# Release of the shared PSUM bank for the spread inverse sums, in a hand-synchronised two-branch cross-attention kernel

A Trainium2 kernel in raw Bass, reviewed for correctness before it was run.

## The reference

~~~python
import numpy as np
import jax
import jax.numpy as jnp
def _softmax(x, axis=-1):
    return jax.nn.softmax(x, axis=axis)
def _gelu(x):
    return jax.nn.gelu(x, approximate=True)
def _silu(x):
    return jax.nn.silu(x)
def _sigmoid(x):
    return jax.nn.sigmoid(x)
def _layernorm(x, axis=-1, eps=1e-05):
    m = jnp.mean(x, axis=axis, keepdims=True)
    v = jnp.var(x, axis=axis, keepdims=True)
    return (x - m) / jnp.sqrt(v + eps)
def _scatter_add(tgt, idx, src, axis=0):
    return tgt.at[idx].add(src)
def _segment_sum(src, seg, n):
    return jax.ops.segment_sum(src, seg, n)
kernel_name = 'mk_xattn_seq_d1_seqx_r2_e184a8'
def setup_inputs(seed: int=0):
    np.random.seed(seed)
    _w = jnp.asarray
    def _rec_inputs():
        import jax
        import jax.numpy as jnp
        _rk = jax.random.key(seed)
        x = -0.0001108 + 0.9999 * jax.random.normal(jax.random.fold_in(_rk, 1), (2, 2048, 640), jnp.float32)
        _lenS = 2048 - jax.random.randint(jax.random.fold_in(_rk, 7), (2,), 0, max(1, 2048 // 4) + 1, jnp.int32)
        _lenS2 = 154 - jax.random.randint(jax.random.fold_in(_rk, 8), (2,), 0, max(1, 154 // 4) + 1, jnp.int32)
        _ctx_2048P = jax.random.normal(jax.random.fold_in(_rk, 11), (2, 16, 1024), jnp.float32)
        _ctx_2048c = jax.random.dirichlet(jax.random.fold_in(_rk, 511), 0.3 * jnp.ones((16,), jnp.float32), (2, 154))
        _ctx_2048t = jnp.einsum('bsk,bkd->bsd', _ctx_2048c, _ctx_2048P)
        _ctx_2048t = _ctx_2048t * jax.lax.rsqrt(jnp.mean(jnp.square(_ctx_2048t)) + 1e-12) * 0.953939
        ctx_2048 = -0.000395056 + 1.00006 * (_ctx_2048t + 0.3 * jax.random.normal(jax.random.fold_in(_rk, 611), (2, 154, 1024), jnp.float32))
        return (x, ctx_2048)
    x, ctx_2048 = _rec_inputs()
    def _L0_xattn_setup():
        import jax, jax.numpy as jnp
        import numpy as np
        NUM_HEADS = 20
        TEXT_LEN = 77
        IP_SCALE = 1.0
        def _attend(q, k, v, sm_scale):
            scores = jnp.einsum('bhsd,bhld->bhsl', q, k) * sm_scale
            probs = jax.nn.softmax(scores, axis=-1)
            return jnp.einsum('bhsl,bhld->bhsd', probs, v)
        def _split_heads(x, h):
            b, s, c = x.shape
            return x.reshape(b, s, h, c // h).transpose(0, 2, 1, 3)
        def _merge_heads(x):
            b, h, s, d = x.shape
            return x.transpose(0, 2, 1, 3).reshape(b, s, h * d)
        key = jax.random.key(seed)
        ks = jax.random.split(key, 8)
        B, S, C, CC, L = (8, 2048, 640, 1024, TEXT_LEN + 4)
        sd_q = 1.0 / np.sqrt(C)
        sd_kv = 1.0 / np.sqrt(CC)
        return {'hidden_states': jax.random.normal(ks[0], (B, S, C), jnp.float32), 'encoder_hidden_states': jax.random.normal(ks[1], (B, L, CC), jnp.float32), 'Wq': jax.random.normal(ks[2], (C, C), jnp.float32) * sd_q, 'Wk': jax.random.normal(ks[3], (C, CC), jnp.float32) * sd_kv, 'Wv': jax.random.normal(ks[4], (C, CC), jnp.float32) * sd_kv, 'Wk_ip': jax.random.normal(ks[5], (C, CC), jnp.float32) * sd_kv, 'Wv_ip': jax.random.normal(ks[6], (C, CC), jnp.float32) * sd_kv, 'Wo': jax.random.normal(ks[7], (C, C), jnp.float32) * sd_q, 'bo': jnp.zeros((C,), jnp.float32)}
    _L0_xattn_all = _L0_xattn_setup()
    _L0_xattn_in = {k: v for k, v in _L0_xattn_all.items() if k in ('Wq', 'Wk', 'Wv', 'Wk_ip', 'Wv_ip', 'Wo', 'bo')}
    del _L0_xattn_all
    return {'x': x, 'ctx_2048': ctx_2048, 'L0_xattn_Wq': _L0_xattn_in['Wq'], 'L0_xattn_Wk': _L0_xattn_in['Wk'], 'L0_xattn_Wv': _L0_xattn_in['Wv'], 'L0_xattn_Wk_ip': _L0_xattn_in['Wk_ip'], 'L0_xattn_Wv_ip': _L0_xattn_in['Wv_ip'], 'L0_xattn_Wo': _L0_xattn_in['Wo'], 'L0_xattn_bo': _L0_xattn_in['bo']}
def reference(x, ctx_2048, L0_xattn_Wq, L0_xattn_Wk, L0_xattn_Wv, L0_xattn_Wk_ip, L0_xattn_Wv_ip, L0_xattn_Wo, L0_xattn_bo):
    import jax
    import jax.numpy as jnp
    def _L0_xattn_ref(hidden_states, encoder_hidden_states, Wq, Wk, Wv, Wk_ip, Wv_ip, Wo, bo):
        import jax, jax.numpy as jnp
        import numpy as np
        NUM_HEADS = 20
        TEXT_LEN = 77
        IP_SCALE = 1.0
        def _attend(q, k, v, sm_scale):
            scores = jnp.einsum('bhsd,bhld->bhsl', q, k) * sm_scale
            probs = jax.nn.softmax(scores, axis=-1)
            return jnp.einsum('bhsl,bhld->bhsd', probs, v)
        def _split_heads(x, h):
            b, s, c = x.shape
            return x.reshape(b, s, h, c // h).transpose(0, 2, 1, 3)
        def _merge_heads(x):
            b, h, s, d = x.shape
            return x.transpose(0, 2, 1, 3).reshape(b, s, h * d)
        residual = hidden_states
        B, S, C = hidden_states.shape
        H = NUM_HEADS
        D = C // H
        sm_scale = 1.0 / jnp.sqrt(jnp.asarray(D, hidden_states.dtype))
        text = encoder_hidden_states[:, :TEXT_LEN, :]
        ip = encoder_hidden_states[:, TEXT_LEN:, :]
        q = _split_heads(hidden_states @ Wq.T, H)
        k = _split_heads(text @ Wk.T, H)
        v = _split_heads(text @ Wv.T, H)
        out_text = _merge_heads(_attend(q, k, v, sm_scale))
        k_ip = _split_heads(ip @ Wk_ip.T, H)
        v_ip = _split_heads(ip @ Wv_ip.T, H)
        out_ip = _merge_heads(_attend(q, k_ip, v_ip, sm_scale))
        out = out_text + IP_SCALE * out_ip
        out = out @ Wo.T + bo
        return out + residual
    x = _L0_xattn_ref(x, ctx_2048, L0_xattn_Wq, L0_xattn_Wk, L0_xattn_Wv, L0_xattn_Wk_ip, L0_xattn_Wv_ip, L0_xattn_Wo, L0_xattn_bo)
    return x
_drawn_inputs = setup_inputs
def setup_inputs(seed=0):
    import zlib
    import numpy as np
    out = dict(_drawn_inputs(seed))
    spreads = {'L0_xattn_bo': (0.0, 0.1)}
    factors = {}
    for name, (base, spread) in spreads.items():
        noise = np.random.default_rng([zlib.crc32(name.encode()), seed]).standard_normal(out[name].shape)
        drawn = base * np.exp(spread * noise) if base else spread * noise
        out[name] = jnp.asarray(drawn.astype(out[name].dtype))
    for name, factor in factors.items():
        out[name] = (out[name] * factor).astype(out[name].dtype)
    return out
~~~

## The kernel before

This version deadlocked:

~~~text
DeadlockException: Deadlock detected!
simulate(): machine quiescent with 44 timeline(s) still parked — deadlock:
  core 0 I-1819: parked on SemWait { wait: SyncWait { sync_type: semaphore, id: 176, ant_name: Some("out_ready"), wait_mode: sem_ge_imm, wait_value: Some(70), wait_reg: None }, receive_overhead_ns: 8 }
  core 0 I-1821: parked on DeviceAcquire { device: Engine { engine: Activation, component: WAIT_STAGE }, role: OTHER, parts: DeviceParts { mask: 65535, mode: 0 } }
  core 0 I-2711: parked on SemWait { wait: SyncWait { sync_type: semaphore, id: 175, ant_name: Some("inv_spread"), wait_mode: sem_ge_imm, wait_value: Some(75), wait_reg: None }, receive_overhead_ns: 11 }
  core 0 I-478: parked on SemWait { wait: SyncWait { sync_type: semaphore, id: 179, ant_name: Some("y_added"), wait_mode: sem_ge_imm, wait_value: Some(70), wait_reg: None }, receive_overhead_ns: 0 }
  core 0 I-5624: parked on DeviceAcquire { device: Engine { engine: PE, component: WAIT_STAGE }, role: OTHER, parts: DeviceParts { mask: 65535, mode: 0 } }
  core 0 I-5624: parked on SemWait { wait: SyncWait { sync_type: semaphore, id: 166, ant_name: Some("max_read"), wait_mode: sem_ge_imm, wait_value: Some(404), wait_reg: None }, receive_overhead_ns: 29 }
  core 0 I-5625: parked on DeviceAcquire { device: Engine { engine: PE, component: WAIT_STAGE }, role: OTHER, parts: DeviceParts { mask: 65535, mode: 0 } }
[cut]
~~~

Parts that the change does not touch are left out, as marked.

~~~python
from contextlib import ExitStack
import numpy as np
import concourse.bass as bass
from concourse import mybir
ACT = mybir.ActivationFunctionType
ALU = mybir.AluOpType
AXIS = mybir.AxisListType
F32 = mybir.dt.float32
F32R = mybir.dt.float32r
P = 128
BATCHES, SEQ, C, CTX_C = 2, 2048, 640, 1024
HEADS, KEYS, BRANCHES = 20, 77, 2
D = C // HEADS
SCALE = float(np.float32(1.0) / np.sqrt(np.float32(D)))
GROUP = P // D
GROUPS = C // P
CTX_CHUNKS = CTX_C // P
N = 256
SUB = N // P
TILES = BATCHES * SEQ // N
STEPS = TILES // BATCHES
UNITS = TILES * GROUPS
BLK = BRANCHES * KEYS
SHIFT_ROW = 3 * D
STACK = SHIFT_ROW + BRANCHES
PASSES = 3
STEPS_OF_PRODUCT = PASSES * GROUPS
MAX_ITEMS = GROUP + 1
SPREAD_LAG = 5
OUT_LAG = 10
HALF = D // 2
WARM_UP = 7
PIECES = [(0, 1), (1, 2), (2, 4), (4, 6), (6, 8)]
DMA = 16
class Unit:
# ... lines 36 to 49 left out
    def uses_of_slot(self, scale=1):
        return self.t * (GROUPS * BATCHES // 2 * scale) + (self.c // 2 + 1) * scale
    def exists(self):
        return not self.fixed or 0 <= self.t < STEPS
def wait(eng, sem, value):
    if not isinstance(value, int) or value > 0:
        eng.wait_ge(sem, value)
def build(nc, x_d, ctx_d, wq_d, wk_d, wv_d, wo_d, bo_d, out_d):
    with ExitStack() as stack:
        def sbuf(name, shape, dt=F32, scope=stack):
            return scope.enter_context(nc.sbuf_tensor(name, shape, dt))
        def psum(name):
            return stack.enter_context(nc.psum_tensor(name, [P, 512], F32))
        def sem(name):
            return stack.enter_context(nc.semaphore(name))
# ... lines 65 to 137 left out
        first_max_ready = sem("first_max_ready")
        max_read = sem("max_read")
        max_in = [sem(f"max_in{s}") for s in range(2)]
        b_ready, b_drained = sem("b_ready"), sem("b_drained")
# ... lines 142 to 155 left out
        INV_STEPS = 3
        K_ITEMS = BRANCHES * GROUPS
# ... lines 158 to 163 left out
        LAST = Unit(STEPS - 1, GROUPS)
        last_out = [x_ps, pv_ps, x_ps, pv_ps, x_ps, *a_ps, *b_ps, q_ps]
        LAST_CHUNKS = [LAST.plus(m) for m in range(-GROUPS, GROUPS)]
# ... lines 167 to 178 left out
        def _(sp):
# ... lines 180 to 200 left out
            def maxima(u):
                wait(sp, max_read, u.number(MAX_ITEMS, MAX_ITEMS))
                sp.dma_start(q_stack[SHIFT_ROW:STACK, u.slot].bitcast(F32),
                             max_rows[:, u.slot, :].bitcast(F32)).then_inc(max_in[u.slot], DMA)
# ... lines 205 to 216 left out
            def emit(u):
                ahead = u.tile_plus(2)
                if u.plus(1).exists():
                    maxima(u.plus(1))
                if u.plus(2).exists():
                    third_block(u.plus(2))
                if u.plus(-OUT_LAG).exists():
                    store(u.plus(-OUT_LAG))
                if u.plus(GROUPS - OUT_LAG).exists():
                    load_residual(u.plus(GROUPS - OUT_LAG))
                if u.g == 2 and ahead.exists():
                    wait(sp, x_lo_done, u.tile(1, 2))
# ... lines 229 to 239 left out
        def _(pool):
# ... lines 241 to 256 left out
            def split_x(u):
                wait(pool, x_hi_done, u.tile(1, 1))
# ... lines 259 to 269 left out
            def add_residual(c):
                wait(pool, y_done, c.number(1, 1))
                wait(pool, res_loaded[c.g], c.tile(DMA, DMA))
                nc.gpsimd.tensor_tensor(res[:, c.g, :], y[:, c.slot, :], res[:, c.g, :], ALU.add).then_inc(y_added, 1)
            def emit(u):
                ahead, norm, chunk = u.tile_plus(1), u.plus(-SPREAD_LAG), u.plus(-OUT_LAG)
                if norm.plus(-1).exists():
                    attn_low(norm.plus(-1))
                if norm.exists():
                    add_branches(norm)
                if u.g == 1 and ahead.exists() and not (u.fixed and u.number() == 1):
                    split_x(ahead)
                if chunk.exists():
                    add_residual(chunk)
            split_x(Unit(0, 0))
# ... lines 285 to 294 left out
        def _(act):
# ... lines 296 to 312 left out
            def keep_pv(u):
                wait(act, pv_ready, u.number(1, 1))
                wait(act, scaled_done, u.number(1, 1 - SPREAD_LAG))
                nc.scalar.activation(pv_sb[:, u.g, :], pv_ps[:], ACT.Copy).then_inc(pv_drained, 1)
            def split_x(u):
                wait(act, x_loaded, u.tile(DMA, DMA))
                wait(act, q_acc, u.number(1, -GROUPS))
                nc.scalar.activation(x_hi[:, u.batch], x_raw[:], ACT.Copy).then_inc(x_hi_done, 1)
            def keep_sums(u):
                wait(act, pv_ready, u.number(1, GROUPS))
                wait(act, inv_done, u.tile(INV_STEPS))
# ... lines 324 to 330 left out
            def emit(u):
                before, ahead, nxt = u.tile_plus(-1), u.tile_plus(2), u.plus(2)
                norm, chunk = u.plus(-1 - SPREAD_LAG), u.plus(-OUT_LAG)
                if u.plus(-1).exists():
                    keep_pv(u.plus(-1))
                if u.g == 0 and before.exists():
                    keep_sums(before)
                if norm.exists():
                    attn_high(norm)
                for j in range(GROUP):
                    exp(u, j)
                if nxt.exists():
                    q_high(nxt)
                    q_top(nxt)
                if chunk.exists():
                    add_bias(chunk)
                if u.g == GROUPS - 1 and ahead.exists():
                    split_x(ahead)
                if u.fixed and u.number() == 0:
# ... lines 350 to 417 left out
        def _(dve):
# ... lines 419 to 434 left out
            def max_piece(u, j, bank):
                if not (u.fixed and u.number() == 0):
                    wait(dve, max_ready, u.number(1, 1))
                nc.vector.tensor_reduce(row_max[:, u.slot, :, j, :].rearrange("p r s -> p s r"),
                                        bank[:, 0:SUB * BLK].rearrange("p (s r n) -> p s r n", s=SUB, r=BRANCHES),
                                        AXIS.X, ALU.max).then_inc(max_read, 1)
            def max_turned(u):
                wait(dve, max_turned_over, u.number(1, 1))
                wait(dve, max_in[u.slot], u.uses_of_slot(DMA) - DMA)
                nc.vector.tensor_copy(max_rows[:, u.slot, :],
                                      a_ps[0][0:BRANCHES * SUB * GROUP, 0:P]).then_inc(max_read, 1)
            def invert_sums(u):
                wait(dve, sums_kept, u.tile(1, 1))
                nc.vector.reciprocal(inv[:], inv[:]).then_inc(inv_done, 1)
                wait(dve, inv_spread, u.number())
                wait(dve, inv_done, u.tile(INV_STEPS, 1))
                nc.vector.tensor_copy(inv_hi[:], inv[:]).then_inc(inv_done, 1)
                wait(dve, inv_done, u.tile(INV_STEPS, 2))
                nc.vector.scalar_tensor_tensor(out=inv_parts[:], in0=inv_hi[:].bitcast(F32), scalar=low_rows[:],
                                               in1=inv[:], op0=ALU.mult, op1=ALU.add).then_inc(inv_done, 1)
            def normalise(u, bank=a_ps[1]):
                wait(dve, inv_spread, u.number(1, 1))
                wait(dve, pv_drained, u.number(1, 1))
                wait(dve, attn_lo_done, u.number(1, -1))
                nc.vector.tensor_tensor(scaled[:, u.slot, :], bank[:], pv_sb[:, u.g, :],
                                        ALU.mult).then_inc(scaled_done, 1)
            def finish_last(n):
                c = LAST_CHUNKS[n]
                dve.wait_ge(out_ready, c.number(1, 1))
                if c.number() < LAST.number():
                    dve.wait_ge(res_loaded[c.g], c.tile(DMA, DMA))
                nc.vector.scalar_tensor_tensor(out=last_place(c), in0=last_out[n][:, 0:N], scalar=bo[:, c.g:c.g + 1],
                                               in1=last_place(c), op0=ALU.add, op1=ALU.add).then_inc(last_added, 1)
            def emit(u):
                norm, nxt = u.plus(-SPREAD_LAG), u.plus(1)
                if nxt.exists():
                    if not (u.fixed and u.number() == 0):
                        for j in range(GROUP):
                            max_piece(nxt, j, max_banks[j])
                    max_turned(nxt)
                if norm.exists() and u.g != 0:
                    normalise(norm)
                if u.g == 0 and u.tile_plus(-1).exists():
                    invert_sums(u.tile_plus(-1))
                if norm.exists() and u.g == 0:
                    normalise(norm)
                if u.plus(2).exists():
                    q_low(u.plus(2))
                if u.fixed and u.number() in range(GROUPS):
                    weight_low(wo_hi[:, u.g], wo_raw[:, u.g], wo_lo[:, u.g], wo_hi_done, u.g + 1, wo_lo_done)
            def keys_low(item):
                br, g = divmod(item, GROUPS)
                dve.wait_ge(k_hi_done, item + 1)
                for j in range(GROUP):
                    rows = slice(j * D, (j + 1) * D)
                    done = nc.vector.scalar_tensor_tensor(
                        out=k_stack[2 * D:3 * D, br, g * GROUP + j],
                        in0=k_banks[br][g % 2][rows, group_cols(g)].rearrange("p (b n) -> p b n", b=BATCHES),
                        scalar=SCALE, in1=k_heads[rows, g, :, br, :].bitcast(F32), op0=ALU.mult, op1=ALU.subtract)
                done.then_inc(k_lo_done, 1)
            def keys_second(item):
                br, g = divmod(item, GROUPS)
                for j in range(GROUP):
                    nc.vector.tensor_copy(k_stack[D:2 * D, br, g * GROUP + j],
                                          k_heads[j * D:(j + 1) * D, g, :, br, :].bitcast(F32)).then_inc(k_copied[1], 1)
            def keep_v(br):
                dve.wait_ge(v_acc, br + 1)
                nc.vector.tensor_copy(v_chan[br][:, 1::2],
                                      v_banks[br][1][:, 0:2 * BATCHES * KEYS].rearrange("p (g n) -> p g n", g=2)
                                      ).then_inc(v_kept[1], 1)
            def place_v(item):
                br, g = divmod(item, GROUPS)
                dve.wait_ge(v_turned, item + 1)
                nc.vector.tensor_copy(v[0:KEYS, br, :, g * P:(g + 1) * P],
                                      turn_banks[item % 3][0:KEYS, 0:BATCHES * P].rearrange("p (b c) -> p b c", b=BATCHES)
                                      ).then_inc(v_done[1], 1)
            text_items, ip_items = range(GROUPS), range(GROUPS, K_ITEMS)
            for item in text_items:
                keys_low(item)
            for item in text_items:
                keys_second(item)
            for item in ip_items:
                keys_low(item)
            weight_low(wq_hi[:], wq_raw[:], wq_lo[:], wq_hi_done, 1, wq_lo_done)
            for item in ip_items:
                keys_second(item)
            keep_v(0)
            q_low(Unit(0, 0))
            nc.vector.memset(probs[64:P], 0.0).then_inc(probs_zeroed, 1)
            for j in range(GROUP):
                dve.wait_ge(first_max_ready, j // 2 + 1)
                max_piece(Unit(0, 0), j, a_ps[j % 2])
            dve.wait_ge(v_zeroed, 1)
            max_turned(Unit(0, 0))
            for item in range(1, GROUPS, 2):
                place_v(item)
            keep_v(1)
            place_v(GROUPS)
            q_low(Unit(0, 1))
            for item in range(GROUPS + 2, K_ITEMS, 2):
                place_v(item)
            for j in range(GROUP):
                max_piece(Unit(0, 1), j, max_banks[j])
            dve.wait_ge(bo_loaded, DMA)
            dve.wait_ge(low_rows_done, 1)
            emit.engine = dve
            stages(emit)
            invert_sums(LAST)
            finish_last(0)
            normalise(LAST, sum_ps)
            for n in (1, 2):
                finish_last(n)
            for g in (1, 2, 3):
                normalise(LAST.plus(g), sum_ps)
                if g + 2 < GROUPS:
                    finish_last(g + 2)
            normalise(LAST.plus(4), sum_ps)
            for n in range(GROUPS, 2 * GROUPS):
                finish_last(n)
        @block.tensor
        def _(pe):
            LAST_CHUNK = PASSES * (GROUPS - 1)
            def product_step(n, out, hi, lo, moving_hi, moving_lo):
                kind, k = divmod(n, GROUPS - 1) if n < LAST_CHUNK else (n - LAST_CHUNK, GROUPS - 1)
                return nc.tensor.matmul(out, (lo if kind == 1 else hi)(k), (moving_lo if kind == 2 else moving_hi)(k),
                                        start=(n == 0), stop=(n == STEPS_OF_PRODUCT - 1), skip_group_check=True)
            def project_q(u, first=0, end=STEPS_OF_PRODUCT):
                if not u.exists():
                    return
                cols = slice(u.g * P, (u.g + 1) * P)
                if first == 0:
                    if u.g == 0:
                        wait(pe, x_lo_done, u.tile(1, 1))
                    wait(pe, q_low_done, u.number())
                for n in range(first, end):
                    done = product_step(n, q_ps[:, 0:N], lambda k: wq_hi[:, k, cols], lambda k: wq_lo[:, k, cols],
                                        lambda k: x_hi[:, u.batch, k, :], lambda k: x_lo[:, u.batch, k, :])
                if end == STEPS_OF_PRODUCT:
                    done.then_inc(q_acc, 1)
            def max_matmuls(u, heads, banks):
                for sub in range(SUB):
                    for j, bank in zip(heads, banks):
                        rows = slice(j * D, (j + 1) * D)
                        done = nc.tensor.matmul(bank[:, sub * BLK:(sub + 1) * BLK],
                                                q_hi[rows, u.slot, sub * P:(sub + 1) * P],
                                                k_heads[rows, u.g, u.batch].rearrange("p r n -> p (r n)"),
                                                start=True, stop=True, skip_group_check=True)
                return done
            def max_scores(u):
                wait(pe, q_hi_done, u.number(1, 1))
                wait(pe, max_read, u.number(MAX_ITEMS))
                wait(pe, scaled_done, u.number(1, -1 - SPREAD_LAG))
                max_matmuls(u, range(GROUP), max_banks).then_inc(max_ready, 1)
            def turn_maxima(u):
                wait(pe, max_read, u.number(MAX_ITEMS, GROUP))
                nc.tensor.transpose(a_ps[0][0:BRANCHES * SUB * GROUP, 0:P],
                                    row_max[:, u.slot].rearrange("p r j s -> p (r j s)"), ident[:]
                                    ).then_inc(max_turned_over, 1)
            def scores(u, j):
                if j == 0:
                    wait(pe, q_low_done, u.number(1, 1))
                    wait(pe, q_third[u.slot], u.uses_of_slot(DMA))
                    wait(pe, max_in[u.slot], u.uses_of_slot(DMA))
                if j < 2 and u.plus(1).exists():
                    wait(pe, max_read, u.number(MAX_ITEMS, MAX_ITEMS + j + 1))
                wait(pe, b_drained, u.number(GROUP, j - 1))
                for br in range(BRANCHES):
                    done = nc.tensor.matmul(b_ps[j % 2][0:KEYS, br * N:(br + 1) * N],
                                            k_stack[0:STACK, br, u.g * GROUP + j, u.batch, :],
                                            q_stack[0:STACK, u.slot, j, :], start=True, stop=True)
                done.then_inc(b_ready, 1)
            def row_sums(u):
                wait(pe, b_drained, u.number(GROUP, GROUP))
                if u.g == 0:
                    wait(pe, sums_kept, u.tile())
                if u.fixed and u.number() == 0:
                    for n in range(2):
                        pe.wait_ge(v_done[n], K_ITEMS // 2)
                for br in range(BRANCHES):
                    c = BRANCHES * u.g + br
                    first = c == 0
                    for j in range(GROUP):
                        nc.tensor.matmul(sum_ps[j * D:(j + 1) * D, 0:N],
                                         sum_first[:] if first else sum_one[:, D - 1 - c:2 * D - 1 - c],
                                         probs[:, j, br * N:(br + 1) * N], start=first,
                                         stop=(c == BRANCHES * GROUPS - 1), skip_group_check=True)
            def weigh_values(u):
                wait(pe, pv_drained, u.number())
                for br in range(BRANCHES):
                    for j in range(GROUP):
                        h = u.g * GROUP + j
                        done = nc.tensor.matmul(pv_ps[j * D:(j + 1) * D, br * N:(br + 1) * N],
                                                v[:, br, u.batch, h * D:(h + 1) * D],
                                                probs[:, j, br * N:(br + 1) * N], start=True, stop=True)
                done.then_inc(pv_ready, 1)
            def spread_matmuls(u, bank):
                for br in range(BRANCHES):
                    sel = spread[:, BRANCHES * u.g + br].rearrange("p j d -> p (j d)")
                    done = nc.tensor.matmul(bank[:, br * N:(br + 1) * N], sel, inv_parts[:], start=True, stop=True)
                done.then_inc(inv_spread, 1)
            def spread_inverse(u):
                if u.g == 0:
                    wait(pe, inv_done, u.tile(INV_STEPS, INV_STEPS))
                wait(pe, scaled_done, u.number())
                wait(pe, max_read, u.number(MAX_ITEMS, (SPREAD_LAG + 1) * MAX_ITEMS + GROUP))
                spread_matmuls(u, a_ps[1])
            def project_out(c):
                wait(pe, y_done, c.number())
                out_chunk(c, x_ps)
            def out_chunk(c, bank):
                cols = slice(c.g * P, (c.g + 1) * P)
                for n in range(STEPS_OF_PRODUCT):
                    if c.g == 0 and n == 0:
                        wait(pe, attn_hi_done, c.number(1, GROUPS - 1))
                    if c.g == 0 and n == 2 * (GROUPS - 1):
                        wait(pe, attn_lo_done, c.number(1, GROUPS - 1))
                    if c.g == 0 and n == LAST_CHUNK:
                        wait(pe, attn_hi_done, c.number(1, GROUPS))
                    if c.g == 0 and n == STEPS_OF_PRODUCT - 1:
                        wait(pe, attn_lo_done, c.number(1, GROUPS))
                    done = product_step(n, bank[:, 0:N], lambda k: wo_hi[:, k, cols], lambda k: wo_lo[:, k, cols],
                                        lambda k: attn_hi[:, c.batch, k, :], lambda k: attn_lo[:, c.batch, k, :])
                done.then_inc(out_ready, 1)
            def end_last_tiles():
                def spread_last(g):
                    if g == 0:
                        pe.wait_ge(inv_done, LAST.tile(INV_STEPS, INV_STEPS))
                    else:
                        pe.wait_ge(scaled_done, LAST.number(1, g))
                    spread_matmuls(LAST.plus(g), sum_ps)
                def grow(k):
                    pe.wait_ge(attn_hi_done, LAST.number(1, k + 1))
                    chunks = [(bank[:, 0:N], slice(m * P, (m + 1) * P)) for m, bank in enumerate(last_out[GROUPS:])]
                    for out, cols in chunks:
                        for w in (wo_hi, wo_lo):
                            nc.tensor.matmul(out, w[:, k, cols], attn_hi[:, LAST.batch, k, :],
                                             start=(k == 0 and w is wo_hi), stop=False, skip_group_check=True)
                    pe.wait_ge(attn_lo_done, LAST.number(1, k + 1))
                    for out, cols in chunks:
                        done = nc.tensor.matmul(out, wo_hi[:, k, cols], attn_lo[:, LAST.batch, k, :], start=False,
                                                stop=(k == GROUPS - 1), skip_group_check=True)
                        if k == GROUPS - 1:
                            done.then_inc(out_ready, 1)
                def chunk(n):
                    if n == 0:
                        pe.wait_ge(scaled_done, LAST.number())
                    elif n == 1:
                        pe.wait_ge(pv_drained, UNITS)
                    else:
                        pe.wait_ge(last_added, n - 1)
                    out_chunk(LAST_CHUNKS[n], last_out[n])
                chunk(0)
                chunk(1)
                spread_last(0)
                chunk(2)
                spread_last(1)
                chunk(3)
                spread_last(2)
                grow(0)
                chunk(4)
                spread_last(3)
                grow(1)
                spread_last(4)
                for k in range(2, GROUPS):
                    grow(k)
            def emit(u):
                nxt, norm, chunk = u.plus(1), u.plus(-SPREAD_LAG), u.plus(-OUT_LAG)
                project_q(u.plus(2), 0, 5)
                scores(u, 0)
                project_q(u.plus(2), 5, 8)
                scores(u, 1)
                project_q(u.plus(2), 8, 12)
                scores(u, 2)
                project_q(u.plus(2), 12)
                scores(u, 3)
                if nxt.exists():
                    turn_maxima(nxt)
                if norm.exists():
                    spread_inverse(norm)
                if chunk.exists():
                    project_out(chunk)
                row_sums(u)
                weigh_values(u)
                if u.plus(2).exists():
                    max_scores(u.plus(2))
                if u.fixed and u.number() == OUT_LAG - 1:
                    pe.wait_ge(wo_lo_done, GROUPS)
            def project_ctx(banks, weights_loaded, br, chunks, done_sem):
                w = stage[br][:].rearrange("p (k c) -> p k c", k=CTX_CHUNKS)
                for k in chunks:
                    for n, (first, _) in enumerate(PIECES):
                        if k == first:
                            pe.wait_ge(ctx_loaded[br][n], DMA)
                            pe.wait_ge(weights_loaded[br][n], DMA)
                    for g in range(GROUPS):
                        done = nc.tensor.matmul(banks[g % 2][:, group_cols(g)], w[:, k, g * P:(g + 1) * P],
                                                ctx[:, br, k].rearrange("p b n -> p (b n)"), start=(k == 0 and g < 2),
                                                stop=(k == CTX_CHUNKS - 1), skip_group_check=True)
                    if k == CTX_CHUNKS - 1:
                        done.then_inc(done_sem, 1)
            def turn_v(item):
                br, g = divmod(item, GROUPS)
                pe.wait_ge(v_kept[g % 2], br + 1)
                if item >= 3:
                    pe.wait_ge(v_done[(item - 3) % 2], (item - 3) // 2 + 1)
                for b in range(BATCHES):
                    done = nc.tensor.transpose(turn_banks[item % 3][0:KEYS, b * P:(b + 1) * P],
                                               v_chan[br][:, g, b * KEYS:(b + 1) * KEYS], ident[:])
                done.then_inc(v_turned, 1)
            pe.wait_ge(consts, 2)
            for _ in range(WARM_UP):
                nc.tensor.matmul(x_ps[:, 0:P], ident[:], ident[:], start=True, stop=True)
            for br in range(BRANCHES):
                project_ctx(k_banks[br], wk_loaded, br, range(CTX_CHUNKS), k_acc)
            project_ctx(v_banks[0], wv_loaded, 0, range(CTX_CHUNKS), v_acc)
            pe.wait_ge(k_lo_done, K_ITEMS)
            pe.wait_ge(consts, 10)
            first = Unit(0, 0)
            def project_ip_values(first_chunk, end):
                project_ctx(v_banks[1], wv_loaded, 1, range(first_chunk, end), v_acc)
            project_ip_values(0, 1)
            pe.wait_ge(wq_lo_done, 1)
            project_q(first)
            project_ip_values(1, 4)
            wait(pe, q_hi_done, 1)
            max_matmuls(first, (0, 1), a_ps).then_inc(first_max_ready, 1)
            project_ip_values(4, 5)
            wait(pe, max_read, 2)
            max_matmuls(first, (2, 3), a_ps).then_inc(first_max_ready, 1)
            project_ip_values(5, 6)
            turn_maxima(first)
            turn_v(0)
            turn_v(1)
            project_ip_values(6, 7)
            for item in range(2, GROUPS):
                turn_v(item)
            project_ip_values(7, CTX_CHUNKS)
            project_q(first.plus(1))
            for item in range(GROUPS, K_ITEMS):
                turn_v(item)
            pe.wait_ge(max_read, MAX_ITEMS)
            wait(pe, q_hi_done, 2)
            max_matmuls(first.plus(1), range(GROUP), max_banks).then_inc(max_ready, 2)
            for n in range(2):
                pe.wait_ge(k_copied[n], K_ITEMS * GROUP)
            pe.wait_ge(rows_picked, BRANCHES)
            emit.engine = pe
            stages(emit)
            end_last_tiles()
def kernel(x, ctx_2048, L0_xattn_Wq, L0_xattn_Wk, L0_xattn_Wv, L0_xattn_Wk_ip, L0_xattn_Wv_ip, L0_xattn_Wo, L0_xattn_bo):
    import concourse.bacc as bacc
    from concourse.bass_utils import run_bass_kernel_spmd
    def chunked(w):
        w = np.asarray(w)
        return np.ascontiguousarray(w.T.reshape(w.shape[1] // P, P, w.shape[0]).transpose(1, 0, 2))
    x = np.asarray(x)
    ctx = np.asarray(ctx_2048)
    arrays = {
        "x_in": np.ascontiguousarray(x.reshape(BATCHES, STEPS, N, GROUPS, P).transpose(1, 0, 4, 3, 2)),
        "ctx_in": np.ascontiguousarray(ctx.reshape(BATCHES, BRANCHES, KEYS, CTX_CHUNKS, P).transpose(4, 1, 3, 0, 2)),
        "wq_in": chunked(L0_xattn_Wq),
        "wk_in": np.stack([chunked(L0_xattn_Wk), chunked(L0_xattn_Wk_ip)]),
        "wv_in": np.stack([chunked(L0_xattn_Wv), chunked(L0_xattn_Wv_ip)]),
        "wo_in": chunked(L0_xattn_Wo),
        "bo_in": np.ascontiguousarray(np.asarray(L0_xattn_bo).reshape(GROUPS, P).T),
    }
    nc = bacc.Bacc("TRN2", target_bir_lowering=False, num_devices=1)
    args = [nc.dram_tensor(name, a.shape, mybir.dt.from_np(a.dtype), kind="ExternalInput").ap()
            for name, a in arrays.items()]
    out = nc.dram_tensor("y_out", (STEPS, BATCHES, P, GROUPS, N), F32, kind="ExternalOutput").ap()
    build(nc, *args, out)
    y = run_bass_kernel_spmd(nc, [arrays], core_ids=[0]).results[0]["y_out"]
    return np.ascontiguousarray(y.transpose(1, 0, 4, 3, 2)).reshape(BATCHES, SEQ, C)
~~~

## The change

The kernel pipelines 80 units (16 tiles of 256 rows times 5 head groups) through hand-written semaphores. `a_ps[1]` serves both the maxima matmuls and the matmuls that spread the inverse softmax sums, so `spread_inverse` first waits until the next unit's maxima have been read out of the bank. The change makes that wait conditional on the next unit existing. In the final step, where no further maxima are computed, the spread goes ahead at once and the drain code for the last two tiles follows.

~~~diff
--- before.py
+++ after.py
@@ -635,9 +635,10 @@
             def spread_inverse(u):
                 if u.g == 0:
                     wait(pe, inv_done, u.tile(INV_STEPS, INV_STEPS))
                 wait(pe, scaled_done, u.number())
-                wait(pe, max_read, u.number(MAX_ITEMS, (SPREAD_LAG + 1) * MAX_ITEMS + GROUP))
+                if u.plus(SPREAD_LAG + 1).exists():
+                    wait(pe, max_read, u.number(MAX_ITEMS, (SPREAD_LAG + 1) * MAX_ITEMS + GROUP))
                 spread_matmuls(u, a_ps[1])
             def project_out(c):
                 wait(pe, y_done, c.number())
                 out_chunk(c, x_ps)
~~~

## The check

The check is the build for the chip, then a run in the instruction-level simulator with its race detector on. The run must end, and the outputs must be finite and agree with the reference within bounds. The ways it can end:

A. it passes
B. a data race: two accesses to the same memory (SBUF, PSUM or DRAM) that nothing orders, a PSUM bank conflict among them
C. a semaphore race: a wait that different increments can meet, or an increment or clear that is not ordered with a wait and can change what the wait sees
D. deadlock or hang: instructions wait on each other for ever, whether the build finds the cycle, the simulator stops, or the run times out
E. NaN or inf turns up in an output or on the way
F. wrong values: finite, but they differ from the reference by more than the check allows
G. a read of memory that was never written or still holds another tile's data, or an access out of bounds
H. the build refuses the kernel: no space, an operand or instruction that the hardware rules do not allow, or a check of the builder such as low-precision accumulation
I. the chip stops the program with an error

## The review, before the run

**The edited wait.** `max_read` gets `GROUP` pieces and one `max_turned` per unit, so it ends at 80·5 = 400. `spread_inverse(u)` waits for 5u + 34. For u = 73 that is 399, which is reachable. For u = 74 it is 404, exactly the parked wait in the report. `u.plus(6).exists()` is false only for u = 74, and units in the register loop always report true, so only that wait disappears.

Dropping it is safe for `a_ps[1]`. Unit 79's pieces were already awaited at step 78, by `turn_maxima(79)` and `spread_inverse(73)`, both at 399. `normalise(73)` is covered by `wait(pe, scaled_done, u.number())` = 74.

**Steady state.**
- `max_scores(s+2)` waits for all of unit s+1's reads and for `scaled_done` ≥ s−4, which covers `normalise(s−5)` on `a_ps[1]`. Safe.
- `b_ps` is protected by `b_drained` and by the `j < 2` wait on `max_read`. Safe.
- The other parked waits (`out_ready` 70, `inv_spread` 75, `y_added` 70) all sit downstream of the removed wait.

**Drain, cycles.** This part was never reached before.
- `chunk(0)` and `chunk(1)` need `attn_*_done` 75 and `pv_drained` 80.
- `spread_last(0)` needs `inv_done` 48, given by `invert_sums(LAST)`.
- `spread_last(g)` needs `scaled_done` 75+g, and the DVE order of `finish_last` and `normalise` matches the PE order.
- No cycle is visible. Parts of the ACT, Pool and SP tails are not shown.

**Drain, banks.**
- `sum_ps`: read by `keep_sums` before `inv_done`, then each spread waits for the preceding `normalise`. Safe.
- `pv_ps`: `pv_drained` ≥ 80, then `last_added` ≥ 2. Safe.
- `a_ps`, `b_ps`, `q_ps` in `grow(0)`: earlier reads are ordered by `max_in`, `scaled_done`, `b_drained` and `q_low_done`. Safe.
- `x_ps` in `chunk(2)` and `chunk(4)`: `last_added` ≥ 1 and ≥ 3. Safe.
- `x_ps` in `chunk(0)`: doubtful.

**The doubtful place.** At step 79 PE runs `project_out(69)` into `x_ps`. ACT drains it with `add_bias(69)`, which raises `y_done` to 70; in the loop the bank's release is `wait(pe, y_done, c.number())`. `chunk(0)` writes chunk 70 into the same `x_ps`, but calls `out_chunk` directly after `pe.wait_ge(scaled_done, LAST.number())`. It never waits for `y_done` ≥ 70.

Other orderings were looked for:
- `scaled_done` 75 comes from `normalise(74)`, which waits for `inv_spread` 75, `pv_drained` 75 and `attn_lo_done` 73. None of them follows `add_bias(69)`.
- At n = 0, `out_chunk` waits for `attn_hi_done` 74, which is `attn_high(73)`. ACT issues that before `exp(79, j)` and `add_bias(69)` in the same step.
- `row_sums(79)` waits for `b_drained` 320, meaning the exps, which also precede `add_bias(69)`.
- `weigh_values(79)` waits for `pv_drained` 79, which is `keep_pv(78)` at the start of ACT's step 79.
- At n = 8, `attn_lo_done` 74 comes from Pool, which has only seen `y_done` 69 by then.
- `attn_hi_done` 75 could order the two, but it is awaited only at n = 12, after twelve writes.

So the `start=True` matmul at n = 0 and ACT's read of `x_ps` are unordered: a write after read on one PSUM bank by two engines. The Trainium skill's page "PSUM — Partial Sum Buffer" calls for guarding PSUM by bank and quadrant. The sixteen matmuls of `row_sums` and `weigh_values` probably leave time for the read, so values may come out right, but a detector of missing order should report it. The `scaled_done` wait would suit an `x_ps` that also held the spread result, which now goes to `a_ps[1]`.

**Numerics and layout.** The edit changes no arithmetic, shape or dtype.

The place of least trust is the n == 0 branch of `chunk` in `end_last_tiles`.

A 0.19, B 0.65, C 0.03, D 0.07, E 0.01, F 0.02, G 0.01, H 0.01, I 0.01

Forecast: B

## The result

The version failed with a data race.

~~~text
PsumBankConflict: PSUM bank conflict (core 0): PE WRITE(x_ps) and the earlier Activation READ(x_ps) both use PSUM bank 1, partitions 0-31, and nothing orders them: the earlier instruction is Activation instruction #1039 and engine PE is only synchronized with Activation instructions through #1038. Two engines may not access one 2048-byte PSUM bank within the same 32-partition quadrant at the same time, reads included and whether or not their bytes overlap (here partitions 0-127 on Activation and 0-127 on PE): the bank is one single-ported RAM per partition and the hardware does not arbitrate. On trn2 the NEFF runs to completion and NRT reports TRAINIUM_NC_ERROR_TYPE_PSUM_COLLISION (NRT_EXEC_COMPLETED_WITH_ERR, code 1004), a colliding read can return corrupted data and a colliding Activation or DVE write is mostly dropped; measured for every pairing of a PE write, an Activation read or write and a DVE read or write in one block, clean across quadrants and across banks. Order the two with a semaphore wait, or put them on different banks. (neuron-cc's scheduler fences such pairs, in a pass concourse does not run; Tile serializes the accesses to each PSUM bank.)
Prior Instruction I-1819 : ACT Activation wait:S[out_ready]>=70 out=[dt.float32@y_set+256:[[512, 128], [1, 256]]] in=[dt.float32@x_ps_set:[[512, 128], [1, 256]], dt.float32@bo_set+4:[[5, 128], [1, 1]], 1, 0] func=ActivationFunctionType.Identity  update:S[y_done]++1
Current Instruction I-5661 :  PE Matmult wait:S[attn_hi_done]>=74 out=[dt.float32@x_ps_set:[[512, 128], [1, 256]]] in=[dt.float32r@attn_hi_set:[[2560, 128], [1, 256]], dt.float32r@wo_hi_set:[[3200, 128], [1, 128]]] start_tensor_calc=True stop_tensor_calc=False tile_size=(128, 128) tile_position=(0, 0) 
~~~

## The repair

A later version passed the same check. Against the failing version:

~~~diff
--- before.py
+++ after.py
@@ -672,19 +672,19 @@
                                              start=(k == 0 and w is wo_hi), stop=False, skip_group_check=True)
                     pe.wait_ge(attn_lo_done, LAST.number(1, k + 1))
                     for out, cols in chunks:
                         done = nc.tensor.matmul(out, wo_hi[:, k, cols], attn_lo[:, LAST.batch, k, :], start=False,
                                                 stop=(k == GROUPS - 1), skip_group_check=True)
                         if k == GROUPS - 1:
                             done.then_inc(out_ready, 1)
                 def chunk(n):
                     if n == 0:
-                        pe.wait_ge(scaled_done, LAST.number())
+                        pe.wait_ge(y_done, LAST.number(1, -GROUPS))
                     elif n == 1:
                         pe.wait_ge(pv_drained, UNITS)
                     else:
                         pe.wait_ge(last_added, n - 1)
                     out_chunk(LAST_CHUNKS[n], last_out[n])
                 chunk(0)
                 chunk(1)
                 spread_last(0)
                 chunk(2)
~~~

## Why

**The fault.** `x_ps` is the bank of the output projection. In the loop, `project_out(c)` fills it, ScalarE's `add_bias` reads it and raises `y_done`, and the next fill is held back by `wait(pe, y_done, c.number())`. The drain breaks this chain. `last_out[0]` is again `x_ps`, but `chunk(0)` goes straight to `out_chunk(LAST_CHUNKS[n], last_out[n])` after this line:

`pe.wait_ge(scaled_done, LAST.number())`

That semaphore is raised by VectorE's `normalise`, which does not read `x_ps`.

**The numbers.** `LAST` is unit 75 and `LAST_CHUNKS[0]` is chunk 70. In the last step, unit 79, PE issues `project_out(69)`, then `row_sums` and `weigh_values`, then `chunk(0)`.

- The prior instruction in the report is an Activation that reads `x_ps`, waits `S[out_ready]>=70` and updates `S[y_done]++1`. That is `add_bias(69)`, and it brings `y_done` to 70.
- The current instruction is a Matmult into `x_ps` with `start_tensor_calc=True` and `S[attn_hi_done]>=74`. That is n = 0 of chunk 70, since `c.number(1, GROUPS - 1)` is 74.

No wait that PE has passed by then follows the read.

- `scaled_done` 75 comes from `normalise(74)`, which does not wait for `add_bias(69)`.
- `attn_hi_done` 74 comes from `attn_high(73)`, which ScalarE issues before the exps and `add_bias(69)` in that step.
- `b_drained` 320, awaited in `row_sums`, covers the exps, which also come first.

The message agrees: the read is Activation #1039 and PE is ordered only through #1038. The code places the last exp of unit 79 directly before that `add_bias`. Since the body of `exp` is left out, reading #1038 as that exp is likely but not shown.

**Why it appeared now.** The earlier version stopped with PE parked on `max_read` 404. In that run I-1819 was parked on `out_ready` 70, so neither the read nor `chunk(0)` had run. The new `exists()` guard in `spread_inverse` let PE go on. It exposed the missing order and did not create it.

**The repair.** One line changes:

`pe.wait_ge(y_done, LAST.number(1, -GROUPS))`

The value is 75 − 5 = 70, the count that `add_bias(69)` itself produces. The wait therefore names the last reader of the bank and is a cure. It closes no cycle with that reader: by the wait that the report prints, `add_bias(69)` needs `out_ready` 70 from `project_out(69)`, which stands earlier in PE's order.

The dropped `scaled_done` wait is not needed at this place. The only PSUM bank that `chunk(0)` writes is `x_ps`, and the first PE write to `a_ps` in the drain is in `grow(0)`, after `spread_last(2)` has waited for `scaled_done` 77. The passing run supports this.

The guard in `spread_inverse` stays in the repaired version and is no part of the cure for the race.

**Not settled.** The report shows missing order. It does not show whether the read and the write overlapped in time, or whether the failing version's values would have been right.

## On a chip

It could do harm, if the two accesses overlap or the write comes first. The Trainium skill's page "PSUM — Partial Sum Buffer" says that a TensorE write and a ScalarE read in one bank and quadrant at once raise `PSUM_COLLISION`, end the run with status 1004 and mostly give the reader wrong data. Nothing shown settles whether they would overlap here, because the sixteen matmuls of `row_sums` and `weigh_values` stand between the two fills of `x_ps`.

## The review in hindsight

The forecast was right, and it named the bank, the reader, the writer and the missing wait that the tool then reported.

The deciding step was to compare the release rule in the loop with the one in the drain: "the bank's release is `wait(pe, y_done, c.number())`", while `chunk(0)` "never waits for `y_done` ≥ 70".

It then tried the semaphores that PE does pass before n = 0 and asked whether each stands after `add_bias(69)` on its own engine. `scaled_done` 75, `attn_hi_done` 74, `b_drained` 320 and `pv_drained` 79 were each closed with a number, which excluded an indirect order through them. It also saw that `attn_hi_done` 75 is awaited only at n = 12, too late for the first write.

It did not stop at the edited line. Having found the removal of the wait for 404 sound, it went on to the drain as code "never reached before". No real flaw shows.

## What to carry to other kernels

When a change clears a deadlock, review the code behind the old stopping point as if it were new, because the run that deadlocked did not test its ordering. Where a drain takes over a PSUM bank from a loop, find the last instruction that read the bank and check that the first write waits for the count that this instruction raises, or for one whose producer is itself ordered after that read. A wait on some other engine's semaphore helps only if its producer is itself ordered after that read. Guard by bank and quadrant, reads included.
